# A change to a kernel

A Trainium2 kernel in raw Bass. Each change is traced through the code before it is run; then its result is given, and at the end why.

## The inputs

From the reference program:

~~~python
kernel_name = 'mk_conv_attn_hybrid_d4_conv_nhwc768_r4_2fae20'
~~~

The reference program's inputs, by name, type and shape:

~~~text
x: float32 [4, 16, 16, 192]
L0_conv_in_proj_w: float32 [192, 192]
L0_conv_conv_w: float32 [96, 1, 3, 3]
L0_conv_conv_b: float32 [96]
L0_conv_x_proj_w: float32 [4, 44, 96]
L0_conv_dt_projs_w: float32 [4, 96, 12]
L0_conv_dt_projs_b: float32 [4, 96]
L0_conv_A_logs: float32 [384, 16]
L0_conv_Ds: float32 [384]
L0_conv_out_norm_g: float32 [96]
L0_conv_out_norm_b: float32 [96]
L0_conv_out_proj_w: float32 [192, 96]
L1_conv_w_qkv: float32 [192, 576]
L1_conv_w_out: float32 [192, 192]
L2_attn_w_qkv: float32 [576, 192]
L2_attn_b_qkv: float32 [576]
L2_attn_w_proj: float32 [192, 192]
L2_attn_b_proj: float32 [192]
L2_attn_w_fc1: float32 [768, 192]
L2_attn_b_fc1: float32 [768]
L2_attn_w_fc2: float32 [192, 768]
L2_attn_b_fc2: float32 [192]
L2_attn_g1: float32 [192]
L2_attn_beta1: float32 [192]
L2_attn_g2: float32 [192]
L2_attn_beta2: float32 [192]
L2_attn_scales: float32 [13]
L2_ffn_gate_w: float32 [16, 192]
L2_ffn_w1: float32 [16, 512, 192]
L2_ffn_w2: float32 [16, 192, 512]
L2_ffn_w3: float32 [16, 512, 192]
L2_ffn_sw1: float32 [1024, 192]
L2_ffn_sw2: float32 [192, 1024]
L2_ffn_sw3: float32 [1024, 192]
L3_attn_w_qkv: float32 [192, 576]
L3_attn_b_qkv: float32 [576]
L3_attn_w_out: float32 [192, 192]
L3_attn_b_out: float32 [192]
L3_ffn_Wr: float32 [8, 192]
L3_ffn_Wi: float32 [8, 768, 192]
L3_ffn_bi: float32 [8, 768]
L3_ffn_Wo: float32 [8, 192, 768]
L3_ffn_bo: float32 [8, 192]
~~~

## The kernel

This version passes the check below. Parts that the changes do not touch are left out, as marked.

~~~python
import concourse.bass as bass
from concourse import mybir
from contextlib import ExitStack
F32 = mybir.dt.float32
BF16 = mybir.dt.bfloat16
F16 = mybir.dt.float16
I16 = mybir.dt.int16
I32 = mybir.dt.int32
U32 = mybir.dt.uint32
ALU = mybir.AluOpType
ACT = mybir.ActivationFunctionType
AX = mybir.AxisListType
ds = bass.ds
NB = 4
HW = 16
L = HW * HW
T = NB * L
C = 192
P = 128
# ... lines 20 to 27 left out
    def sb(self, name, shape, dt=F32):
        return self.stack.enter_context(self.nc.sbuf_tensor(name, shape, dt))
    def ps(self, name, shape, dt=F32):
# ... lines 31 to 52 left out
class GroupNorm:
    N = 2 * NB
    def __init__(self, ctx, pre, buffers=None):
        s = lambda n: ctx.sem(f"{pre}_{n}")
        self.stats, self.gmean, self.spread, self.gvar = s("gn_stats"), s("gn_gmean"), s("gn_spread"), s("gn_gvar")
        self.var, self.std, self.scale, self.out = s("gn_var"), s("gn_std"), s("gn_scale"), s("gn_out")
        sb = lambda n, sh: (buffers or ctx).sb(f"{pre}_{n}", sh)
# ... lines 60 to 66 left out
    def vector(self, v, src, dst, ps, ready, order=range(2 * NB)):
        N = self.N
        for i in range(N):
            h, b = divmod(i, NB)
# ... lines 71 to 76 left out
        v.tensor_copy(self.gm[:, :], ps[:, 0:N]).then_inc(self.spread, 1)
        v.wait_ge(self.spread, 1)
        v.tensor_tensor(self.d[:, :], self.mv[:, :, 0], self.gm[:, :], ALU.subtract).then_inc(self.spread, 1)
        v.wait_ge(self.spread, 2)
        v.tensor_tensor(self.e[:, :], self.d[:, :], self.d[:, :], ALU.mult).then_inc(self.spread, 1)
        v.wait_ge(self.spread, 3)
        v.tensor_tensor(self.e[:, :], self.e[:, :], self.mv[:, :, 1], ALU.add).then_inc(self.spread, 1)
# ... lines 84 to 86 left out
        v.reciprocal(self.rs[:, :], self.sd[:, :]).then_inc(self.scale, 1)
        v.wait_ge(self.scale, 1)
        for i in order:
            h, b = divmod(i, NB)
            v.tensor_scalar(dst[:, h, b * L:(b + 1) * L], src[:, h, b * L:(b + 1) * L],
                            self.gm[:, i:i + 1], self.rs[:, i:i + 1], ALU.subtract, ALU.mult).then_inc(self.out, 1)
    def tensor(self, pe, group, ps, ready=None):
# ... lines 94 to 98 left out
        pe.wait_ge(self.spread, 4)
# ... lines 100 to 103 left out
class LayerNorm:
# ... lines 105 to 111 left out
    def vector(self, v, use, src, dst, eps, ready=None):
# ... lines 113 to 124 left out
        v.reciprocal(self.rs[:, :], self.sd[:, :]).then_inc(self.rstd, 1)
# ... lines 126 to 141 left out
PR = NB * (HW + 1) + 2
# ... lines 143 to 149 left out
def scan_layer(nc, const, X, D):
    with ExitStack() as stack:
        ctx = Ctx(nc, stack)
# ... lines 153 to 171 left out
        ps = ctx.ps("ps_l1", [P, 8, BANK])
        d_dram = nc.dram_tensor("scan_d", (KD, DI, T), F32, kind="Internal").ap()
        S = lambda n: ctx.sem(f"l1_{n}")
# ... lines 175 to 191 left out
        turned, stats, var, std, rstd, normed, back, gate, res_ps, res = (
            S("turned"), S("stats"), S("var"), S("std"), S("rstd"), S("normed"), S("back"), S("gate"), S("res_ps"), S("res"))
# ... lines 194 to 209 left out
        before = inner.sb("before_f", [P, P])
        gn = GroupNorm(ctx, "l1", inner)
        padded_rows = pad[:, 0:NB * (HW + 1), :].rearrange("p (b r) w -> p b r w", r=HW + 1)
# ... lines 213 to 215 left out
        def images_of_tap(n, half):
            i, j = divmod(n, 3)
            rows = pad[:, i:i + NB * (HW + 1), j:j + HW].rearrange("p (b r) w -> p b r w", r=HW + 1)
            return rows[:, 2 * half:2 * half + 2, 0:HW, :]
        with nc.Block() as block:
            @block.sync
            def _(sp_):
# ... lines 223 to 225 left out
                for dst, src in ((w_in, "w_in"), (cw, "cw"), (cb, "cb"), (const["ident"], "ident"), (Dk, "Dk"), (gamma, "out_g"),
# ... lines 227 to 235 left out
                sp_.dma_start(const["scratch_x"].rearrange("(p n) c -> p n c", p=P),
                              const["zero"][:, :].unsqueeze(1).broadcast_to([P, SLOTS // P, XW])).then_inc(const["scratch_clear"], 16)
# ... lines 238 to 245 left out
            def _(v):
                gn.vector(v, xT, xn, ps[0:CH, 7, :], lambda e, i: e.wait_ge(loaded_xT[i // NB], 16),
# ... lines 248 to 250 left out
                v.tensor_copy(const["identb"][:, :], const["ident"][:, :]).then_inc(constants, 1)
                v.tensor_copy(const["identh"][:, :], const["ident"][:, :]).then_inc(constants, 1)
# ... lines 253 to 269 left out
                v.tensor_copy(const["before"][:, :], before[:, :]).then_inc(constants, 1)
            @block.scalar
            def _(act):
                gn.scalar(act)
                act.wait_ge(loaded_w, 112)
                for n in range(PTAPS):
                    at = TAPS - PTAPS + n
                    act.activation(diag[:, n, :], const["ident"][0:DI, 0:DI], ACT.Copy, scale=cw[:, at:at + 1]).then_inc(diagonal, 1)
                act.wait_ge(folded, 1)
                act.activation(W[:, :, :].rearrange("p k c -> p (k c)"), ps[0:DI, 6, 0:KD * DI], ACT.Copy).then_inc(folded_sb, 1)
                act.wait_ge(cleared, 1)
                for half in range(NHALF):
                    act.wait_ge(proj, half + 1)
                    act.activation(padded_rows[:, 2 * half:2 * half + 2, 1:1 + HW, 1:1 + HW],
                                   images(ps[0:DI, half, :]), ACT.Copy).then_inc(padded, 1)
                act.wait_ge(summed, 1)
                act.activation(diag[:, PTAPS, :], const["ident"][0:DI, 0:DI], ACT.Copy, scale=Dsum[:, 0:1]).then_inc(diagonal, 1)
# ... lines 287 to 289 left out
                act.activation(zg[:, :], zs[:, :], ACT.Copy, scale=gamma[:, 0:1]).then_inc(gated, 1)
                act.activation(zb[:, :], zs[:, :], ACT.Copy, scale=beta[:, 0:1]).then_inc(gated, 1)
# ... lines 292 to 349 left out
        with nc.Block() as block:
            @block.sync
            def _(sync):
# ... lines 353 to 355 left out
                def spread(n):
# ... lines 357 to 362 left out
                    sync.dma_start(d_sp[:, n % NSP, :], rows.unsqueeze(0).broadcast_to([NS, CG, T])).then_inc(spread_d[n % NSP], 16)
                store(0)
                for n in range(NSP):
                    spread(n)
                for i in range(1, KD):
                    store(i)
                for n in range(NSP, N):
# ... lines 370 to 376 left out
                    spread(n)
# ... lines 378 to 385 left out
            def _(v):
                v.tensor_copy(turned_images(xc[:, 1, :]), images(xc[:, 0, :])).then_inc(ordered, 1)
                v.wait_ge(q_loaded, 16)
                v.reciprocal(qw["rc"][:], qw["sc"][:]).then_inc(q_inverse, 1)
# ... lines 390 to 444 left out
                v.reciprocal(rs[:, :], sd[:, :]).then_inc(rstd, 1)
                v.wait_ge(rstd, 1)
                for t in range(NT):
                    v.tensor_scalar(yn[:, t, :], ps[:, t, 0:DI], mv[:, t, 0:1], rs[:, t:t + 1],
                                    ALU.subtract, ALU.mult).then_inc(normed, 1)
# ... lines 450 to 459 left out
            def _(act):
                def take(i, j):
                    act.wait_ge(bc_ps, 2 * i + j + 1)
                    act.activation((Bb, Cb)[j][:, ORDER[i], :], banks(4 + 2 * j, 6 + 2 * j), ACT.Copy).then_inc(bc_sb, 1)
                act.wait_ge(loaded_p, 64)
                for i, k in enumerate(ORDER):
# ... lines 466 to 473 left out
                    if i == 0:
                        act.activation(Am[:, :], Alog[:, :], ACT.Exp).then_inc(A_done, 1)
                        act.wait_ge(A_done, 1)
                        act.activation(Am[:, :], Am[:, :], ACT.Copy, scale=-1.0).then_inc(A_done, 1)
# ... lines 478 to 498 left out
                for n in range(N):
# ... lines 500 to 503 left out
                    if n % NG < 2:
                        at = 0 if forward(n) else L - 1
                        act.activation(dst[:, :, at:at + 1], const["zero"][:, 0:NB].unsqueeze(2), ACT.Copy).then_inc(started, 1)
# ... lines 507 to 514 left out
                    if n == STEPS + 1:
                        act.wait_ge(y_added, STEPS)
                        act.activation(ysum[:, 0, :], banks(6, 8, DI), ACT.Copy).then_inc(y_out, 1)
# ... lines 518 to 521 left out
            def _(pe):
# ... lines 523 to 551 left out
                def spread(n):
# ... lines 553 to 565 left out
                def add(n):
                    m = n % STEPS
                    if n < N - 1:
                        pe.wait_ge(weighted, n + 1)
                    for half in range(NHALF):
                        if n == N - 1:
                            pe.wait_ge(weighted_last, half + 1)
                        mm = pe.matmul(ps[0:DI, 6 + half, :], selT[:, n % NG, :], hC[:, n % 2, half * BANK:(half + 1) * BANK],
                                       start=(n == STEPS), stop=(m == STEPS - 1))
                        if half or n == N - 1:
                            mm.then_inc(y_added, 1)
                for n in range(N + 2):
                    if n < N:
                        spread(n)
# ... lines 580 to 586 left out
                for t in range(NT):
                    pe.wait_ge(y_out, 2 + t // 4)
                    pe.matmul(ps[:, t, 0:DI], tile(ysum[:, 1, :], t),
                              const["ident"][0:DI, 0:DI], start=True, stop=True).then_inc(turned, 1)
                for half in range(NHALF):
                    for t in range(4 * half, 4 * half + 4):
                        pe.wait_ge(normed, t + 1)
                        mm = pe.matmul(ps[0:DI, 4 * half, (t % 4) * P:(t % 4 + 1) * P], yn[:, t, :], const["ident"][:, :],
                                       start=True, stop=True)
                    mm.then_inc(back, 1)
                for t in range(NT):
                    pe.wait_ge(gate, t // 4 + 1)
                    mm = pe.matmul(ps[:, (1, 2, 3, 5)[t // 2], (t % 2) * C:(t % 2 + 1) * C], tile(gt, t), w_out[:, :],
                                   start=True, stop=True)
                    if t % 2:
                        mm.then_inc(res_ps, 1)
        ctx.clear()
NH = 12
HE = 16
HG = 4
HK = 7
QT = L // P
KN = 11 * HW
PAIR = 6 * HE
NG3 = NH // HG
VPAD = 3 * 32
def neighbour_layer(nc, K, X, D):
    with ExitStack() as stack:
        ctx = Ctx(nc, stack)
        xT = ctx.sb("n_xT", [CH, 2, T])
        xn = ctx.sb("n_xn", [CH, 2, T])
        group = ctx.sb("n_group", [CH, CH])
        wqk = ctx.sb("n_wqk", [CH, 2, 4 * CH])
        wv = ctx.sb("n_wv", [CH, 2, C])
        wo = ctx.sb("n_wo", [P, 3, C])
        picks = ctx.sb("n_picks", [CH, 18, PAIR], F16)
        spread = ctx.sb("n_spread", [P, P])
        hi = ctx.sb("n_hi", [CH, 4, T], F16)
        lo = ctx.sb("n_lo", [CH, 4, T], F16)
        Q = ctx.sb("n_Q", [P, NH, T], F16)
        Kp = ctx.sb("n_K", [P, NH // 2, T], F16)
        V = ctx.sb("n_V", [P, VPAD + NT * NH * P])
        nm = ctx.sb("n_nm", [P, 2, QT, NH])
# ... lines 630 to 636 stand in the diff
        S = lambda n: ctx.sem(f"l2_{n}")
        loaded, masked, x_turned, x_sb, cleared = S("loaded"), S("masked"), S("x_turned"), S("x_sb"), S("cleared")
        proj, high, split, v_proj, v_sb = S("proj"), S("high"), S("split"), S("v_proj"), S("v_sb")
# ... lines 640 to 652 stand in the diff
            @block.sync
            def _(sync):
                for dst, src in ((group, "group"), (wqk, "n_wqk"), (wv, "n_wv"), (picks, "n_picks"), (spread, "n_spread"), (wo, "n_wo")):
                    sync.dma_start(dst[:], D[src]).then_inc(loaded, 16)
                sync.dma_start(Q[PAIR:P, :, :], D["n_qmask"].unsqueeze(1).broadcast_to([P - PAIR, NH, T])).then_inc(masked, 16)
                sync.dma_start(Kp[PAIR:P, :, :], D["n_kmask"].unsqueeze(1).broadcast_to([P - PAIR, NH // 2, T])).then_inc(masked, 16)
            @block.gpsimd
            def _(pool):
                pool.memset(V[:, :], 0.0).then_inc(cleared, 1)
                pool.memset(nmT[:], 0.0).then_inc(cleared, 1)
                pool.wait_ge(cleared, 1)
                pool.memset(values(0, NT)[:, :, HE:HE + 1], 1.0).then_inc(cleared, 1)
            @block.vector
            def _(v):
                gn.vector(v, xT, xn, ps[0:CH, 7, :], lambda e, i: e.wait_ge(x_sb, 2 * NHALF))
                def low(i):
                    half, o = i // 4, ORDER[i % 4]
                    at = slice(half * BANK, (half + 1) * BANK)
                    v.wait_ge(high, i + 1)
                    v.scalar_tensor_tensor(lo[:, o, at], ps[0:CH, i if i < 4 else 2 + i % 2, :], QS if o < 2 else 1.0, hi[:, o, at],
                                           ALU.mult, ALU.subtract).then_inc(split, 1)
                def take(u):
                    half, j = divmod(u, UNITS)
                    at = slice(half * BANK, (half + 1) * BANK)
                    dst = Kp[0:PAIR, j // 3, at] if j % 3 == 0 else Q[0:PAIR, 2 * (j // 3) + j % 3 - 1, at]
                    v.wait_ge(picked, u + 1)
                    v.tensor_copy(dst, ps[0:PAIR, 4 + u % 4, :]).then_inc(picked_vec, 1)
                def top(n):
                    b, h = divmod(n, NH)
                    v.wait_ge(scores, n + 1)
                    v.tensor_reduce(nm[:, b % 2, :, h], ps[:, n % 2, 0:QT * KN].rearrange("p (q k) -> p q k", q=QT), AX.X, ALU.max,
                                    negate=True).then_inc(peak, 1)
                def take_tops(b):
                    v.wait_ge(nm_turned, b + 1)
                    if b == 0:
                        v.wait_ge(cleared, 2)
# ... lines 689 to 702 stand in the diff
                                    ps[:, 4, 0:2 * C].rearrange("p (t c) -> p t c", t=2), ALU.add).then_inc(added, 1)
                for i in range(4):
                    low(i)
                for u in range(1, UNITS, 2):
                    take(u)
                for h in range(NH):
                    top(h)
                    if h < 4:
                        low(4 + h)
                    elif h < 10:
                        for u in range(UNITS + 3 * (h - 4), UNITS + 3 * (h - 3)):
                            if u % 2:
                                take(u)
                take_tops(0)
                for n in range(LAST):
                    b, h = divmod(n, NH)
# ... lines 719 to 730 stand in the diff
                    act.wait_ge(x_turned, n + 1)
                    act.activation(xT[:, n % 2, (n // 2) * BANK:(n // 2 + 1) * BANK], ps[0:CH, n, :], ACT.Copy).then_inc(x_sb, 1)
                gn.scalar(act)
                def take_high(i):
                    half, o = i // 4, ORDER[i % 4]
                    act.wait_ge(proj, i + 1)
                    act.activation(hi[:, o, half * BANK:(half + 1) * BANK], ps[0:CH, i if i < 4 else 2 + i % 2, :], ACT.Copy,
                                   scale=QS if o < 2 else 1.0).then_inc(high, 1)
                def take(u):
                    half, j = divmod(u, UNITS)
                    at = slice(half * BANK, (half + 1) * BANK)
                    dst = Kp[0:PAIR, j // 3, at] if j % 3 == 0 else Q[0:PAIR, 2 * (j // 3) + j % 3 - 1, at]
                    act.wait_ge(picked, u + 1)
                    act.activation(dst, ps[0:PAIR, 4 + u % 4, :], ACT.Copy).then_inc(picked_act, 1)
                def exponentials(n):
                    act.wait_ge(scored, n + 1)
                    if n >= 3:
                        act.wait_ge(summed, n - 2)
                    act.activation(PT[:, n % 3, :, :].rearrange("p k q -> p (k q)"), ps[:, 2 + n % 2, 0:2 * KN], ACT.Exp).then_inc(expd, 1)
                def take_output(n):
                    act.wait_ge(summed, HG * (n + 1))
                    if n >= 2:
                        act.wait_ge(normed, n - 1)
                    act.activation(OTr[:, n % 2, :], ps[:, 5 + n % 2, 0:L], ACT.Copy).then_inc(o_sb, 1)
                for i in range(4):
                    take_high(i)
                for u in range(0, UNITS, 2):
                    take(u)
                act.wait_ge(cleared, 1)
                for n in range(NT // 2):
                    act.wait_ge(v_proj, n + 1)
                    act.activation(values(2 * n, 2 * n + 2)[:, :, 0:HE], ps[:, n, 0:2 * C].rearrange("p (x e) -> p x e", e=HE), ACT.Copy
                                   ).then_inc(v_sb, 1)
                for h in range(NH):
                    if h < 4:
                        take_high(4 + h)
                    elif h < 10:
# ... lines 768 to 778 stand in the diff
                    for t in range(4):
                        mm = pe.transpose(ps[0:CH, n, t * P:(t + 1) * P],
                                          X[:, (n // 2) * 4 + t, (n % 2) * CH:(n % 2 + 1) * CH], K["ident"][:, :])
                    mm.then_inc(x_turned, 1)
                pe.wait_ge(loaded, 96)
                gn.tensor(pe, group, ps[0:CH, 7, :])
                pe.wait_ge(gn.out, 8)
                def project(i):
                    half, o = i // 4, ORDER[i % 4]
                    if i >= 6:
                        pe.wait_ge(split, i - 1)
                    elif i >= 4:
                        pe.wait_ge(v_sb, i - 1)
                    for c in range(2):
                        mm = pe.matmul(ps[0:CH, i if i < 4 else 2 + i % 2, :], wqk[:, c, o * CH:(o + 1) * CH],
                                       xn[:, c, half * BANK:(half + 1) * BANK], start=(c == 0), stop=(c == 1))
                    mm.then_inc(proj, 1)
                def pick(u):
                    half, j = divmod(u, UNITS)
                    pair, role = divmod(j, 3)
                    chunk, at = divmod(pair, 3)
                    pe.wait_ge(split, 4 * half + 2 * chunk + 2)
                    if u >= 4:
                        pe.wait_ge(picked_vec if u % 2 else picked_act, (u - 4) // 2 + 1)
                    col = 2 * at if role == 0 else 6 + 2 * (2 * at + role - 1)
                    src = chunk + (2 if role == 0 else 0)
                    span = slice(half * BANK, (half + 1) * BANK)
                    out = ps[0:PAIR, 4 + u % 4, :]
                    pe.matmul(out, picks[:, col, :], hi[:, src, span], start=True, stop=False)
                    pe.matmul(out, picks[:, col + 1, :], lo[:, src, span], start=False, stop=True).then_inc(picked, 1)
                def score(n):
                    b, h = divmod(n, NH)
                    if h % 2 == 0 and b % 2 == 0:
                        u = UNITS * (b // 2) + 3 * (h // 2) + 2
# ... lines 813 to 823 left out
                def turn_tops(b):
                    pe.wait_ge(peak, NH * (b + 1))
                    if b == 0:
                        pe.wait_ge(picked_act, UNITS)
                    pe.wait_ge(added, max(b - 1, 0))
                    for q in range(QT):
                        mm = pe.transpose(ps[0:NH, 4, q * P:(q + 1) * P], nm[:, b % 2, q, :], K["ident"][:, :])
                    mm.then_inc(nm_turned, 1)
                def score_turned(n):
                    b, h = divmod(n, NH)
                    if h == 0:
                        pe.wait_ge(nm_sb, b + 1)
                    if n < 2:
                        pe.wait_ge(split, 7 + n)
                    else:
                        pe.wait_ge(expd, n - 1)
                    for k in range(QT):
                        out = ps[:, 2 + n % 2, k * KN:(k + 1) * KN]
                        pe.matmul(out, Kp[:, h // 2, b * L + k * P:b * L + (k + 1) * P], Q[:, h, qspan(b, k)], start=True, stop=False)
                        mm = pe.matmul(out, K["identh"][:, h:h + 1].broadcast_to([P, P]), nmT[:, b % 2, k * (L - KN):k * (L - KN) + KN],
                                       start=False, stop=True)
                    mm.then_inc(scored, 1)
                def output(n):
                    b, h = divmod(n, NH)
                    n4, s = divmod(n, HG)
                    bank = ps[:, 5 + n4 % 2, 0:L]
                    if s == 0:
                        if n4 >= 2:
                            pe.wait_ge(o_sb, n4 - 1)
                        elif n4 == 0:
                            pe.wait_ge(cleared, 3)
                        pe.matmul(bank, K["zero"][:, 0:P], K["zero"][:, 0:L], start=True, stop=False)
                    pe.wait_ge(expd, n + 1)
                    for k in range(QT):
                        at = VPAD + ((2 * b + k) * NH + h) * P - 32 * s
# ... lines 859 to 868 stand in the diff
                    pe.wait_ge(nm_sb, min(b + 2, NB))
                    for t in range(2):
                        for g in range(NG3):
                            mm = pe.matmul(ps[:, 4, t * C:(t + 1) * C], OT[:, b % 2, g, t * P:(t + 1) * P], wo[:, g, :],
                                           start=(g == 0), stop=(g == NG3 - 1))
                    mm.then_inc(o_proj, 1)
                for i in range(4):
                    project(i)
                for u in range(UNITS):
                    pick(u)
                for n in range(NT // 2):
                    pe.wait_ge(split, n + 1)
                    for t in (2 * n, 2 * n + 1):
                        for c in range(2):
                            mm = pe.matmul(ps[:, n, (t % 2) * C:(t % 2 + 1) * C], xn[:, c, t * P:(t + 1) * P], wv[:, c, :],
                                           start=(c == 0), stop=(c == 1))
                    mm.then_inc(v_proj, 1)
                for h in range(NH):
                    score(h)
                    if h < 4:
                        project(4 + h)
                    elif h < 10:
                        for u in range(UNITS + 3 * (h - 4), UNITS + 3 * (h - 3)):
                            pick(u)
                turn_tops(0)
                for n in range(LAST):
                    b, h = divmod(n, NH)
                    if b + 1 < NB and h < NH // 2:
                        score((b + 1) * NH + 2 * h)
                        score((b + 1) * NH + 2 * h + 1)
                    if n < HEADS:
# ... lines 900 to 911 stand in the diff
EXP_N = 30
CENTRE = 1536.0
(S_N1, S_WQKV, S_QKV, S_ATTN, S_WPROJ, S_SV, S_R1, S_N2, S_WFC1, S_ACT, S_WFC2, S_M2, S_R2) = range(13)
(K_QKV, K_ATTN, K_X0, K_BI, K_CI, K_INV, K_QB, K_CLAMP, K_XC, K_PROJ, K_FC1, K_FC2, K_T0, K_T1, K_CENTRE, K_FLOOR, K_SQUARE) = range(17)
def quantised_layer(nc, K, X, D, ln):
    with ExitStack() as stack:
        ctx = Ctx(nc, stack)
        sc, rc, wqk, wv, wp, w1, w2 = (K["q"][n] for n in ("sc", "rc", "wqk", "wv", "wp", "w1", "w2"))
        U = ctx.sb("q_U", [P, NT, C])
        N = ctx.sb("q_N", [P, NT, C])
        Ni = ctx.sb("q_Ni", [P, NT, C], BF16)
        nh = ctx.sb("q_nh", [CH, 2, T], F16)
        nT = ctx.sb("q_nT", [CH, 2, T], BF16)
        kf = ctx.sb("q_kf", [P, 17])
        cols = ctx.sb("q_cols", [CH, 2, 2])
        rows = ctx.sb("q_rows", [P, 5, C])
        bqk = ctx.sb("q_bqk", [P, 6])
        b1 = ctx.sb("q_b1", [P, FT])
        XI = ctx.sb("q_XI", [P, P], F16)
        st = ctx.sb("q_st", [P, NT, 6])
        mv = ctx.sb("q_mv", [P, NT, 2])
        sd = ctx.sb("q_sd", [P, NT])
        rs = ctx.sb("q_rs", [P, 2, NT])
        qh = ctx.sb("q_qh", [P, 4, BANK], F16)
        qk = ctx.sb("q_qk", [P, 6 * T], BF16)
        qkb = ctx.sb("q_qkb", [P, 6, L], BF16)
        vh = ctx.sb("q_vh", [P, 2, 2 * C], F16)
        vi = ctx.sb("q_vi", [P, NT * C], BF16)
        lt = ctx.sb("q_lt", [P, 2, QT, L], F16)
        nm = ctx.sb("q_nm", [P, 2, QT])
        xi = ctx.sb("q_xi", [P, 2, QT, L], F16)
        qi = ctx.sb("q_qi", [P, 2, QT * L], F16)
        e2 = ctx.sb("q_e2", [P, 2, QT, L], I16)
# ... lines 945 to 952 left out
        OT = ctx.sb("q_OT", [CH, 2, T])
# ... lines 954 to 956 left out
        ps = ctx.ps("ps_l3", [P, 8, BANK])
        S = lambda n: ctx.sem(f"l3_{n}")
        loaded, vec, constants, scaled, stats, var, std, normed, turned_n, centred, n_ready, n_part = (
            S("loaded"), S("vec"), S("constants"), S("scaled"), S("stats"), S("var"), S("std"), S("normed"), S("turned_n"),
# ... lines 961 to 972 left out
        identb = K["identb"]
        flat = lambda a: a[:, :, :].rearrange("p a b -> p (a b)")
        Os_flat = flat(Os)
        HEADS = NB * NH
        GROUP = NH // 2
        LAG = 10
        STEPS = HEADS + LAG + 2
# ... lines 980 to 982 left out
        with nc.Block() as block:
# ... lines 984 to 988 left out
            def _(pool):
# ... lines 990 to 995 left out
                for h in range(HEADS):
# ... lines 997 to 1001 left out
                    if h % HG == HG - 1 and h < HEADS - NH:
                        pool.wait_ge(scores, h + 1)
                        take(h // NH + 1, h % NH // HG)
            @block.vector
            def _(v):
# ... lines 1007 to 1026 left out
                step(v.reciprocal(rs[:, 0, :], sd[:, :]))
# ... lines 1028 to 1031 left out
                step(v.reciprocal(rs[:, 1, :], sd[:, :]))
                step(v.tensor_tensor(rs[:, 1, :], rs[:, 1, :], rs[:, 0, :], ALU.mult))
                for t in range(NT):
                    v.tensor_scalar(N[:, t, :], X[:, t, :], mv[:, t, 0:1], rs[:, 1, t:t + 1], ALU.subtract, ALU.mult).then_inc(normed, 1)
# ... lines 1036 to 1059 left out
                step(v.reciprocal(k(K_INV), k(K_X0)))
# ... lines 1061 to 1064 left out
                v.tensor_scalar(XI[:, :], K["ident"][:, :], k(K_XC), -1.0, ALU.mult, ALU.mult).then_inc(constants, 1)
# ... lines 1066 to 1070 left out
                def values(n):
# ... lines 1072 to 1074 left out
                    v.scalar_tensor_tensor(vh[:, n % 2, :].rearrange("p (t c) -> p t c", t=2), ps[:, LATE[n], 0:2 * C].rearrange("p (t c) -> p t c", t=2),
                                           k(K_QKV), rows[:, 2, :].unsqueeze(1).broadcast_to([P, 2, C]), ALU.mult, ALU.add).then_inc(v_steps, 1)
# ... lines 1077 to 1106 left out
                def factors(j):
# ... lines 1108 to 1112 left out
                    step(v.reciprocal(f0[:, at], sf))
# ... lines 1114 to 1119 left out
                for n in range(STEPS):
                    if n < HEADS:
                        start(n)
                    if 0 <= n - LAG - 1 < HEADS:
                        take_turned(n - LAG - 1)
                    if 0 <= n - 2 < HEADS:
# ... lines 1126 to 1138 left out
                v.wait_ge(factor, 2 * NB)
# ... lines 1140 to 1142 left out
                def row(i):
                    return rows[:, i, :].unsqueeze(1).broadcast_to([P, NT, C])
# ... lines 1145 to 1151 left out
                for n in range(NT // 2):
                    v.wait_ge(o_proj, n + 1)
                    step(v.scalar_tensor_tensor(pj[:, 2 * n * C:2 * (n + 1) * C].rearrange("p (t c) -> p t c", c=C),
                                                ps[:, n, 0:2 * C].rearrange("p (t c) -> p t c", c=C), k(K_PROJ),
                                                rows[:, 3, :].unsqueeze(1).broadcast_to([P, 2, C]), ALU.mult, ALU.add))
# ... lines 1157 to 1186 left out
            def _(act):
# ... lines 1188 to 1231 left out
                def take_sums(b):
                    act.wait_ge(summed, (b + 1) * NH)
                    act.activation(Os_flat[:, b * QT * C:(b + 1) * QT * C], ps[:, 4, 0:QT * C], ACT.Copy).then_inc(o_sb, 1)
                act.wait_ge(constants, 1)
                shift(0)
                for n in range(STEPS):
                    if n + 1 < HEADS:
# ... lines 1239 to 1241 left out
                    if 0 <= n - LAG < HEADS:
                        weigh(n - LAG)
                    if 0 <= n - 1 < HEADS:
                        squares(n - 1)
                    if n < HEADS:
# ... lines 1247 to 1249 left out
                take_sums(NB - 1)
                for n in range(2 * NHALF):
                    act.wait_ge(o_turned, n + 1)
                    act.activation(OT[:, n % 2, (n // 2) * BANK:(n // 2 + 1) * BANK], ps[0:CH, 4 + n, :], ACT.Copy).then_inc(oT_sb, 1)
                ln.scalar(act, 0)
                for c in range(2):
                    act.wait_ge(turned2, c + 1)
                    act.activation(nT[:, c, :], ps[0:CH, 6 + c, :].bitcast(BF16), ACT.Copy).then_inc(n_sb2, 1)
# ... lines 1258 to 1263 left out
            def _(pe):
                for half in range(NHALF):
                    for t in range(4 * half, 4 * half + 4):
                        pe.wait_ge(normed, t + 1)
                        for c in range(2):
                            mm = pe.transpose(ps[0:CH, 4 + 2 * half + c, (t % 4) * P:(t % 4 + 1) * P], N[:, t, c * CH:(c + 1) * CH],
                                              K["ident"][:, :])
                            if t % 4 == 3:
                                mm.then_inc(turned_n, 1)
                pe.wait_ge(K["q"]["quantised"], 20)
# ... lines 1274 to 1297 left out
                def score(h):
                    group = h % NH // HG
# ... lines 1300 to 1303 left out
                    if h % HG == 0:
                        pe.wait_ge(taken, h // NH * 6 + 2 * group + 2)
                    at = slice(32 * (h % HG), 32 * (h % HG) + HE)
# ... lines 1307 to 1310 left out
                def turn(g):
# ... lines 1312 to 1316 left out
                    for kt in range(QT):
                        for q in range(QT):
                            mm = pe.transpose(ps[:, 2 + g % 2, 0:L].bitcast(F16)[:, kt * L + q * P:kt * L + (q + 1) * P],
                                              pi[:, g % 2, q, kt * P:(kt + 1) * P], K["identh"][:, :])
                    mm.then_inc(turned, 1)
                def remainder(r):
# ... lines 1323 to 1325 left out
                    pe.matmul(ps[:, 5 + r % 2, :], K["identh"][:, :], xi[:, r % 2, :, :].rearrange("p q k -> p (q k)"), start=True, stop=False)
# ... lines 1327 to 1341 left out
                for n in range(STEPS):
                    if n + 1 < HEADS:
                        score(n + 1)
                    if 0 <= n - LAG - 1 < HEADS:
                        turn(n - LAG - 1)
                    if 0 <= n - 1 < HEADS:
                        remainder(n - 1)
                    if 0 <= n - LAG - 2 < HEADS:
# ... lines 1350 to 1354 left out
                pe.wait_ge(o_sb, NB)
                for n in range(2 * NHALF):
                    half, c = divmod(n, 2)
                    for t in range(4):
                        mm = pe.transpose(ps[0:CH, 4 + n, t * P:(t + 1) * P], Os[:, 4 * half + t, c * CH:(c + 1) * CH], K["ident"][:, :])
                    mm.then_inc(o_turned, 1)
                pe.wait_ge(oT_sb, 2 * NHALF)
                for t in range(NT):
                    for c in range(2):
                        mm = pe.matmul(ps[:, t // 2, (t % 2) * C:(t % 2 + 1) * C], OT[:, c, t * P:(t + 1) * P], wp[:, c * C:(c + 1) * C],
# ... lines 1365 to 1391 left out
class Turned:
    def __init__(self, ctx):
        self.turned, self.copied = ctx.sem("uT_turned"), ctx.sem("uT_copied")
    def tensor(self, pe, use, ln, ln_use, U, ps, ident):
        for n in range(4):
            for t in range(4):
                ln.done(pe, ln_use, (n // 2) * 4 + t)
                mm = pe.transpose(ps[0:CH, n, t * P:(t + 1) * P], U[:, (n // 2) * 4 + t, (n % 2) * CH:(n % 2 + 1) * CH],
                                  ident[:, :])
            mm.then_inc(self.turned, 1)
    def scalar(self, act, use, uT, ps):
        for n in range(4):
            act.wait_ge(self.turned, 4 * use + n + 1)
            act.activation(uT[:, n % 2, (n // 2) * BANK:(n // 2 + 1) * BANK], ps[0:CH, n, :], ACT.Copy).then_inc(self.copied, 1)
# ... lines 1406 to 1419 left out
def expert_layer(nc, K, X, D, ln, pre, use, routed, tiles, gated, out=None):
# ... lines 1421 to 1448 left out
    with ExitStack() as stack:
        ctx = Ctx(nc, stack)
# ... lines 1451 to 1499 left out
        ps = ctx.ps(f"ps_{pre}", [P, 8, BANK])
        half_bank = lambda n: ps[:, n, 0:PARTS_X * P].bitcast(F16)
        S = lambda n: ctx.sem(f"{pre}_{n}")
# ... lines 1503 to 1520 left out
        with nc.Block() as block:
            @block.sync
            def _(sync):
# ... lines 1524 to 1544 left out
                def load_rows(n):
# ... lines 1546 to 1549 left out
                    sync.dma_start(xg[n % 3][:, :, :], K["scratch_x"][n * BS:(n + 1) * BS, :].rearrange("(i p) c -> p i c", p=P)
                                   ).then_inc(x_in[n % 3], 16)
                def store(n):
                    sync.wait_ge(taken, n + 1)
                    sync.dma_start(K["scratch_y"][n * BS:(n + 1) * BS, :].rearrange("(i p) c -> p i c", p=P),
# ... lines 1555 to 1576 left out
            def _(pool):
# ... lines 1578 to 1587 left out
                def scatter(n):
                    j, t = divmod(n, NT)
                    if n == 0:
                        pool.wait_ge(K["scratch_clear"], 16)
# ... lines 1592 to 1594 left out
                    pool.indirect_dma_start(out=K["scratch_x"][:, :],
                                            out_offset=bass.IndirectOffsetOnAxis(ap=slot[:, n:n + 1], axis=0),
                                            in_=U16[:, t, :], in_offset=None).then_inc(scattered, 16)
                def gather(t, j):
# ... lines 1599 to 1601 left out
                    pool.indirect_dma_start(out=got[:, t, j, :], out_offset=None, in_=K["scratch_y"][:, :],
# ... lines 1603 to 1618 left out
            def _(v):
# ... lines 1620 to 1666 left out
                spread = lambda a: a.unsqueeze(2).broadcast_to([P, NT, routed])
                if gated:
                    step(v.tensor_reduce(mx[:, :], lp, AX.X, ALU.max))
                    step(v.tensor_tensor(lg[:], lp, spread(mx[:, :]), ALU.subtract))
                    v.wait_ge(route_act, 1)
                    step(v.tensor_reduce(mx[:, :], lg[:], AX.X, ALU.add))
                    step(v.reciprocal(mx[:, :], mx[:, :]))
                    step(v.tensor_tensor(lg[:], lg[:], spread(mx[:, :]), ALU.mult))
# ... lines 1675 to 1684 left out
                grid = iota[:, :].unsqueeze(1).broadcast_to([P, NT, routed])
                for j in range(2):
                    step(v.tensor_tensor(pick[:, j, :, :], grid, bestf[:, :, j:j + 1].broadcast_to([P, NT, routed]), ALU.is_equal))
# ... lines 1688 to 1691 left out
                else:
# ... lines 1693 to 1695 left out
                    step(v.reciprocal(wts[:, :, 0], wts[:, :, 0]))
# ... lines 1697 to 1709 left out
                over_experts = lambda a: a[:, :].unsqueeze(1).broadcast_to([P, NT, routed])
# ... lines 1711 to 1713 left out
                step(v.tensor_tensor(tmp[:], pick[:], place[:].unsqueeze(1).broadcast_to([P, 2, NT, routed]), ALU.mult))
                step(v.tensor_reduce(slotf[:], tmp[:], AX.X, ALU.add))
                v.tensor_copy(slot[:, :], slotf[:].rearrange("p j t -> p (j t)")).then_inc(placed, 1)
                step(v.tensor_tensor(past[:], upto[:, :].unsqueeze(1).broadcast_to([P, OVER, routed]),
                                     iota[:, 0:OVER].unsqueeze(2).broadcast_to([P, OVER, routed]), ALU.is_le))
# ... lines 1719 to 1721 left out
                if not gated:
                    split_up(0)
                    step(v.tensor_tensor(comb[:], pick[:, 0, :, :], wts[:, :, 0:1].broadcast_to([P, NT, routed]), ALU.mult))
                    step(v.tensor_tensor(tmp[:, 0, :, :], pick[:, 1, :, :], wts[:, :, 1:2].broadcast_to([P, NT, routed]), ALU.mult))
# ... lines 1726 to 1768 left out
            def _(act):
                def split_up(w):
# ... lines 1771 to 1774 left out
                    act.activation(wa_hi[a][:, :], st_a[w % NST][:, :], ACT.Copy, scale=WS).then_inc(hi_ab, 1)
                    act.activation(wb_hi[a][:, :], st_b[w % NST][:, :], ACT.Copy, scale=WS).then_inc(hi_ab, 1)
                def split_down(w):
# ... lines 1778 to 1781 left out
                    act.activation(wd_hi[a][:, :], st_d[w % NST][:, :], ACT.Copy, scale=WS).then_inc(hi_d, 1)
                ln.scalar(act, use)
                act.wait_ge(loaded, 64 if gated else 80)
                act.activation(ga[:, 0, :], ga_f[:, :], ACT.Copy, scale=WS).then_inc(gate_hi, 1)
                act.activation(gb[:, 0, :], gb_f[:, :], ACT.Copy, scale=WS).then_inc(gate_hi, 1)
                for n in range(2):
                    at = slice(n * NT // 2, (n + 1) * NT // 2)
                    ln.done(act, use, (n + 1) * NT // 2 - 1)
                    act.activation(U16[:, at, 0:CA], U[:, at, 0:CA], ACT.Copy, scale=XS).then_inc(row_hi, 1)
                    act.activation(U16[:, at, 2 * CA:C + CA], U[:, at, CA:C], ACT.Copy, scale=XS).then_inc(row_hi, 1)
                for q in (0, 2):
                    act.wait_ge(dense_turned, q + 1)
                    act.activation(xd[:, q, :, :].rearrange("p a t -> p (a t)"), half_bank(q), ACT.Copy).then_inc(dense_sb, 1)
# ... lines 1795 to 1801 left out
                def turn_rows(b):
# ... lines 1803 to 1806 left out
                    act.activation(xt[n % 2][:, :, :].rearrange("p a t -> p (a t)"), half_bank(4 + n % 2), ACT.Copy).then_inc(turned_sb, 1)
                def take(b):
# ... lines 1809 to 1812 left out
                    act.activation(o_sb[:, n % 2, :, :], ps[:, 6 + b % 2, :].rearrange("p (i c) -> p i c", i=2)[:, :, 0:C], ACT.Copy,
# ... lines 1814 to 1841 left out
            def _(pe):
                for q in range(4):
                    pe.wait_ge(row_lo, 2 * (q // 2 + 1))
                    pe.wait_ge(row_hi, 2 * (q // 2 + 1))
                    for part in range(PARTS_X):
                        for i in range(2):
                            mm = pe.transpose(half_bank(q)[:, part * BS + i * P:part * BS + (i + 1) * P],
                                              U16[:, 2 * q + i, part * P:(part + 1) * P], K["identh"][:, :])
# ... lines 1850 to 1862 left out
                def turn(b):
# ... lines 1864 to 1867 left out
                    for part in range(PARTS_X):
                        for i in range(2):
                            mm = pe.transpose(half_bank(4 + n % 2)[:, part * BS + i * P:part * BS + (i + 1) * P],
                                              xg[n % 3][:, i, part * P:(part + 1) * P], K["identh"][:, :])
# ... lines 1872 to 1916 left out
                def rank():
# ... lines 1918 to 1920 left out
                    pe.matmul(ps[:, 7, 0:NR], K["before"][:, :], flat, start=True, stop=False)
                    for t in range(NT - 1):
                        pe.matmul(ps[:, 7, at(t + 1)].rearrange("p (t e) -> p t e", e=routed), K["all"][:, :],
                                  both[:, t, :].unsqueeze(1).broadcast_to([P, NT - 1 - t, routed]), start=False, stop=(t == NT - 2))
                    for t in range(NT):
                        mm = pe.matmul(ps[:, 5, 0:routed], K["all"][:, :], both[:, t, :], start=(t == 0), stop=(t == NT - 1))
# ... lines 1927 to 1930 left out
                if not gated:
                    pe.wait_ge(picked, 2)
                    for t in range(NT):
                        mm = pe.transpose(ps[0:routed, t // 4, (t % 4) * P:(t % 4 + 1) * P], comb[:, t, :], K["ident"][:, :])
# ... lines 1935 to 1956 left out
def attention_layer(nc, K, X, D, ln, tr, use):
    with ExitStack() as stack:
        ctx = Ctx(nc, stack)
# ... lines 1960 to 1974 left out
        OT = ctx.sb("a_OT", [CH, 2, 2, L])
        ps = ctx.ps("ps_l5", [P, 8, BANK])
        S = lambda n: ctx.sem(f"l5_{n}")
        loaded, biased, proj, evac, vals, v_sb = S("loaded"), S("biased"), S("proj"), S("evac"), S("vals"), S("v_sb")
        scores, peak, expd, norm, normed, turned, turned_sb, out_ps, out_sb, res_ps, res = (
            S("scores"), S("peak"), S("expd"), S("norm"), S("normed"), S("turned"), S("turned_sb"), S("out_ps"), S("out_sb"),
            S("res_ps"), S("res"))
        with nc.Block() as block:
# ... lines 1983 to 1988 left out
            def _(v):
# ... lines 1990 to 1992 left out
                v.tensor_tensor(X[:], X[:], rows[:, 1, :].unsqueeze(1).broadcast_to([P, NT, C]), ALU.add).then_inc(biased, 1)
                v.tensor_scalar(bqk[:, 0:2], bqk[:, 0:2], C ** -0.5, None, ALU.mult).then_inc(biased, 1)
                for q in range(NT // 2):
                    v.wait_ge(vals, q + 1)
                    v.tensor_tensor(vt[:, 2 * q:2 * q + 2, :], ps[:, 4 + q, 0:2 * C].rearrange("p (a c) -> p a c", a=2),
                                    rows[:, 0, :].unsqueeze(1).broadcast_to([P, 2, C]), ALU.add).then_inc(v_sb, 1)
                v.wait_ge(biased, 2)
                for n in range(NB + 3):
                    if n < NB:
# ... lines 2002 to 2005 left out
                    if 1 <= n <= NB:
                        b = n - 1
                        v.wait_ge(expd, 2 * b + 2)
                        v.reciprocal(rs[:, 2 * b:2 * b + 2], sums[:, 2 * b:2 * b + 2]).then_inc(norm, 1)
# ... lines 2010 to 2012 left out
                        for q in range(QT):
                            v.tensor_scalar(Pn[:, b % 2, q, :], Pr[:, b % 2, q, :], rs[:, 2 * b + q:2 * b + q + 1], None,
                                            ALU.mult).then_inc(normed, 1)
# ... lines 2016 to 2025 left out
            def _(act):
# ... lines 2027 to 2035 left out
                for n in range(NB + 2):
                    if n < NB:
                        b = n
                        act.wait_ge(peak, b + 1)
                        if b >= 2:
                            act.wait_ge(normed, 2 * b - 2)
# ... lines 2042 to 2045 left out
                    if n >= 2:
# ... lines 2047 to 2050 left out
                        act.activation(OT[:, b % 2, :, :], ps[0:CH, 4 + b % 2, :].rearrange("p (c t) -> p c t", c=2),
                                       ACT.Copy).then_inc(out_sb, 1)
            @block.tensor
            def _(pe):
                tr.tensor(pe, use - 2, ln, use, U, ps, K["ident"])
# ... lines 2056 to 2074 left out
                for n in range(NB + 3):
                    if n < NB:
# ... lines 2077 to 2084 left out
                    if 1 <= n <= NB:
                        b = n - 1
                        pe.wait_ge(normed, 2 * b + 2)
                        if b >= 2:
                            pe.wait_ge(turned_sb, b - 1)
                        for k in range(QT):
                            for q in range(QT):
                                mm = pe.transpose(ps[:, 2 + b % 2, k * L + q * P:k * L + (q + 1) * P],
                                                  Pn[:, b % 2, q, k * P:(k + 1) * P], K["ident"][:, :])
                        mm.then_inc(turned, 1)
                    if 2 <= n <= NB + 1:
# ... lines 2096 to 2104 left out
                    if n >= 3:
# ... lines 2106 to 2109 left out
                        for q in range(QT):
                            for c in range(2):
                                mm = pe.matmul(ps[:, 6 + b % 2, q * C:(q + 1) * C], OT[:, b % 2, c, q * P:(q + 1) * P], wo[:, c, :],
# ... lines 2113 to 2115 left out
def program(nc, D, out):
    with ExitStack() as stack:
        ctx = Ctx(nc, stack)
        X = ctx.sb("X", [P, NT, C])
        K = {"ident": ctx.sb("ident", [P, P]), "identb": ctx.sb("identb", [P, P], BF16), "identh": ctx.sb("identh", [P, P], F16),
             "before": ctx.sb("before", [P, P], BF16), "all": ctx.sb("all", [P, P], BF16),
# ... lines 2122 to 2128 left out
        scan_layer(nc, K, X, D)
        if LAYERS > 1:
            neighbour_layer(nc, K, X, D)
        ln = LayerNorm(ctx)
        tr = Turned(ctx)
        if LAYERS > 2:
            quantised_layer(nc, K, X, D, ln)
        if LAYERS > 3:
            expert_layer(nc, K, X, D, ln, "m", 1, 16, 4, True)
        if LAYERS > 4:
            attention_layer(nc, K, X, D, ln, tr, 2)
        if LAYERS > 5:
            expert_layer(nc, K, X, D, ln, "g", 3, 8, 6, False, out)
def _layouts(i):
# ... lines 2143 to 2164 left out
    def padded_heads(w):
        z = np.zeros((C, 3, HG, 32), w.dtype)
        z[..., :HE] = w.reshape(C, 3, HG, HE)
# ... lines 2168 to 2196 left out
    z = np.zeros((2, 3, HG, 32), bq.dtype)
    z[..., :HE] = bq[:2 * C].reshape(2, 3, HG, HE)
# ... lines 2199 to 2237 left out
    o["ident"] = f(np.eye(P))
# ... lines 2239 to 2247 left out
def kernel(**inputs):
# ... lines 2249 to 2258 left out
    return r.results[0]["out"].reshape(NB, HW, HW, C)
~~~

## The check

Each version is built for the chip and then run in the instruction-level simulator with its race detector on. The run must end, and the outputs must be finite and agree with the reference within bounds. A version can fail by a data race, a semaphore race, a deadlock, NaN or inf, wrong values, a read of memory that it has not written, or a refusal by the build. The simulator fills memory that was never written with NaN and refuses most reads of bytes that still belong to an earlier tile. The race detector takes semaphore waits and drains, with what follows from them, as order. Queue order serves between TensorE's matmuls and transposes, except in the row-tile case below; on another engine it does not order a compute instruction's write after an earlier compute instruction's read, whatever the distance. It also counts as data races, when nothing orders them, two engines on one PSUM bank and 32-partition quadrant, reads included; two matmuls from different row tiles of one tiling mode into one bank and quadrant; and two Pool instructions in which different Q7 cores both read or both write the same 16 partitions, the cores being counted from each operand's start partition. A wait on an engine's compute instruction covers its earlier compute instructions. Most reads of SBUF or PSUM bytes last written under another tensor's name are refused, padding included.

## Change 1, to the kernel above

~~~diff
--- before.py
+++ after.py
@@ -630,7 +630,8 @@
         nmT = ctx.sb("n_nmT", [P, 2, L], F16)
         PT = ctx.sb("n_PT", [P, 3, 2, KN])
         OTr = ctx.sb("n_OTr", [P, 2, L])
-        rec = ctx.sb("n_rec", [P, 2, L])
+        inv = ctx.sb("n_inv", [P, 2, QT, HG])
+        rec = ctx.sb("n_rec", [P, 2, QT, P])
         OT = ctx.sb("n_OT", [P, 2, NG3, L])
         gn = GroupNorm(ctx, "l2")
         ps = ctx.ps("ps_l2", [P, 8, BANK])
@@ -640,13 +641,14 @@
         picked, picked_act, picked_vec = S("picked"), S("picked_act"), S("picked_vec")
         scores, peak, nm_turned, nm_sb, scored, expd, summed = (
             S("scores"), S("peak"), S("nm_turned"), S("nm_sb"), S("scored"), S("expd"), S("summed"))
+        sums_turned, widened = S("sums_turned"), S("widened")
         o_sb, bc, inverse, normed, o_proj, added = S("o_sb"), S("bc"), S("inverse"), S("normed"), S("o_proj"), S("added")
         QS = HE ** -0.5
         ORDER = (0, 2, 1, 3)
         UNITS = 3 * NH // 2
         HEADS = NB * NH
         GROUPS = NB * NG3
-        LAST = HEADS + 6
+        LAST = HEADS + 9
         values = lambda t0, t1: V[:, VPAD + t0 * NH * P:VPAD + t1 * NH * P].rearrange("p (x c) -> p x c", c=P)
         qspan = lambda b, k: slice(b * L + k * (L - KN), b * L + k * (L - KN) + KN)
         with nc.Block() as block:
@@ -689,14 +691,15 @@
                     if b >= 2:
                         v.wait_ge(scored, NH * (b - 1))
                     v.tensor_copy(nmT[0:NH, b % 2, :], ps[0:NH, 4, 0:L]).then_inc(nm_sb, 1)
+                def invert(n):
+                    v.wait_ge(sums_turned, n + 1)
+                    v.reciprocal(inv[:, n % 2, :, :], ps[:, 7, 0:QT * HG].rearrange("p (q s) -> p q s", q=QT)).then_inc(inverse, 1)
                 def normalise(n):
                     b, g = divmod(n, NG3)
                     v.wait_ge(bc, n + 1)
-                    v.reciprocal(rec[:, n % 2, :], ps[:, 7, 0:L]).then_inc(inverse, 1)
-                    v.wait_ge(inverse, n + 1)
                     if b >= 2:
                         v.wait_ge(o_proj, b - 1)
-                    v.tensor_tensor(OT[:, b % 2, g, :], OTr[:, n % 2, :], rec[:, n % 2, :], ALU.mult).then_inc(normed, 1)
+                    v.tensor_tensor(OT[:, b % 2, g, :], OTr[:, n % 2, :], ps[:, 7, 0:L], ALU.mult).then_inc(normed, 1)
                 def add(b):
                     v.wait_ge(o_proj, b + 1)
                     v.tensor_tensor(X[:, 2 * b:2 * b + 2, :], X[:, 2 * b:2 * b + 2, :],
@@ -719,12 +722,14 @@
                     if b + 1 < NB and h < NH // 2:
                         top((b + 1) * NH + 2 * h)
                         top((b + 1) * NH + 2 * h + 1)
-                    if b + 1 < NB and h == 7:
+                    if b + 1 < NB and h == 9:
                         take_tops(b + 1)
                     if n >= 6 and (n - 6) % HG == 0 and (n - 6) // HG < GROUPS:
-                        normalise((n - 6) // HG)
-                    if n >= 17 and (n - 17) % NH == 0:
-                        add((n - 17) // NH)
+                        invert((n - 6) // HG)
+                    if n >= 9 and (n - 9) % HG == 0 and (n - 9) // HG < GROUPS:
+                        normalise((n - 9) // HG)
+                    if n >= 20 and (n - 20) % NH == 0:
+                        add((n - 20) // NH)
             @block.scalar
             def _(act):
                 for n in range(2 * NHALF):
@@ -768,11 +773,20 @@
                         for u in range(UNITS + 3 * (h - 4), UNITS + 3 * (h - 3)):
                             if u % 2 == 0:
                                 take(u)
+                def widen(n):
+                    act.wait_ge(inverse, n + 1)
+                    if n >= 2:
+                        act.wait_ge(bc, n - 1)
+                    act.activation(rec[:, n % 2, :, :].rearrange("p q (s w) -> p (q s) w", s=HG),
+                                   inv[:, n % 2, :, :].rearrange("p q s -> p (q s)").unsqueeze(2).broadcast_to([P, QT * HG, P // HG]),
+                                   ACT.Copy).then_inc(widened, 1)
                 for n in range(LAST):
                     if n < HEADS:
                         exponentials(n)
                     if n >= 5 and (n - 5) % HG == 0 and (n - 5) // HG < GROUPS:
                         take_output((n - 5) // HG)
+                    if n >= 7 and (n - 7) % HG == 0 and (n - 7) // HG < GROUPS:
+                        widen((n - 7) // HG)
             @block.tensor
             def _(pe):
                 for n in range(2 * NHALF):
@@ -859,10 +873,18 @@
                         mm = pe.matmul(bank[:, k * (L - KN):k * (L - KN) + KN], V[:, at:at + P], PT[:, n % 3, k, :],
                                        start=False, stop=(s == HG - 1 and k == QT - 1))
                     mm.then_inc(summed, 1)
-                def spread_sums(n):
+                def turn_sums(n):
                     pe.wait_ge(o_sb, n + 1)
-                    pe.wait_ge(inverse, n)
-                    pe.matmul(ps[:, 7, 0:L], spread[:, :], OTr[:, n % 2, :], start=True, stop=True).then_inc(bc, 1)
+                    pe.wait_ge(normed, n)
+                    for q in range(QT):
+                        mm = pe.matmul(ps[:, 7, q * HG:(q + 1) * HG], OTr[:, n % 2, q * P:(q + 1) * P],
+                                       spread[:, :].rearrange("p (s w) -> p s w", w=P // HG)[:, :, 0], start=True, stop=True)
+                    mm.then_inc(sums_turned, 1)
+                def spread_inverse(n):
+                    pe.wait_ge(widened, n + 1)
+                    for q in range(QT):
+                        mm = pe.matmul(ps[:, 7, q * P:(q + 1) * P], rec[:, n % 2, q, :], K["ident"][:, :], start=True, stop=True)
+                    mm.then_inc(bc, 1)
                 def project_out(b):
                     pe.wait_ge(normed, NG3 * (b + 1))
                     pe.wait_ge(added, b)
@@ -900,12 +922,14 @@
                         score_turned(n)
                     if 2 <= n < HEADS + 2:
                         output(n - 2)
-                    if b + 1 < NB and h == 7:
+                    if b + 1 < NB and h == 9:
                         turn_tops(b + 1)
                     if n >= 6 and (n - 6) % HG == 0 and (n - 6) // HG < GROUPS:
-                        spread_sums((n - 6) // HG)
-                    if n >= 16 and (n - 16) % NH == 0:
-                        project_out((n - 16) // NH)
+                        turn_sums((n - 6) // HG)
+                    if n >= 9 and (n - 9) % HG == 0 and (n - 9) // HG < GROUPS:
+                        spread_inverse((n - 9) // HG)
+                    if n >= 19 and (n - 19) % NH == 0:
+                        project_out((n - 19) // NH)
         ctx.clear()
 FF = 4 * C
 FT = FF // P
~~~

### Trace

1. Hunks in order.
 - Buffers: `inv` [P,2,2,4] is new; `rec` changes from [P,2,L] to [P,2,QT,P], the same 2048 bytes per partition.
 - Semaphores: `sums_turned` and `widened` are new; `LAST` goes from 54 to 57.
 - Vector: `invert` reads bank 7 columns 0:8 and increments `inverse`. `normalise` multiplies by bank 7 directly and increments `normed`.
 - Vector schedule: `take_tops` h 7→9, `invert` at n=6+4k, `normalise` at 9+4k, `add` at 20+12b.
 - Scalar: `widen` at 7+4k writes `rec` and increments `widened`.
 - Tensor: `turn_sums` at 6+4k writes bank 7 columns 0:8 (`sums_turned`); `spread_inverse` at 9+4k writes bank 7 columns 0:256 (`bc`).
 - Tensor schedule: `turn_tops` h 7→9, `project_out` at 19+12b.

2. Constants: HEADS=48, GROUPS=12, NG3=3, HG=4, QT=2, L=256. Last trips: `turn_sums`/`invert` 50, `take_output` 49, `widen` 51, `spread_inverse`/`normalise` 53, `project_out` 19,31,43,55, `add` 20,32,44,56. All fall below 57, with 12 groups and 4 batches each.

3. Do the values agree? `turn_sums` gives out[token,s] = Σp OTr[p,token]·spread[p,32s]. The old matmul gave row m the sum Σp spread[p,m]·OTr[p,·], so row 32s, which holds head s's first value, had to carry head s's sum. The n_spread layout is left out, but that old use fixes column 32s. `widen` sets rec[token,q,32s+w]=inv[token,q,s]. `spread_inverse` with the identity gives out[m,t]=rec[t,q,m], the inverse for head m//32 at token t. Multiplying by `OTr[:, n % 2, :]` restores the old quotient, up to rounding. The values match.

4. Operand legality. The moving operand `spread...[:, :, 0]` is [128,4], step 32, fp32 in SBUF. The stationary `OTr` slice is 128×128. In `normalise` only one tensor input is PSUM, and the Trainium skill allows VectorE at most one such input. The `widen` output merges q (step 128) with s (4 steps of 32), which is one uniform step; its input repeats with step 0 on a read. The PSUM outputs are fp32 within one bank. Nothing here is disallowed.

5. Does the second `start=True` in bank 7 harm the first half? In `turn_sums`, q=1 clears the bits over the bank; the Trainium skill says that clears bits and not data, and nothing accumulates after q=0. `spread_inverse` has the same form. Both halves stay intact.

6. Bank 7, first trip. Its earlier users are group norm and pick units with u%4=3, which the vector engine reads. `turn_sums(0)` waits `o_sb` 1, which follows `summed` 4, `expd`, `scored` and `nm_sb` 1. `take_tops(0)` raises `nm_sb` after all vector `take` calls, and a wait covers the engine's earlier instructions. Old readers have finished.

7. Bank 7, general trip n. PE writes the sums after `pe.wait_ge(normed, n)`, so `normalise(n-1)` has read. `invert(n)` waits `sums_turned` n+1. PE overwrites in `spread_inverse(n)` after `widened` n+1, which follows `inverse` n+1, set by the completed read. `normalise(n)` waits `bc` n+1. The removed `inverse` wait in `turn_sums` is replaced by `normed`, which is the later read. PE and the vector engine alternate strictly, so there is no bank collision.

8. `inv` slot reuse: can `invert(2)` overwrite inv[0] while `widen(0)` reads? `invert(2)` waits `sums_turned` 3. That matmul is at PE trip 14, after `spread_inverse(0)` at trip 9, which waited `widened` 1. PE matmuls complete in program order and the wait precedes issue, so the read is over.

9. `rec` slot reuse: `widen(n)` waits `bc` n-1 for n≥2, which is `spread_inverse(n-2)` complete. Only `spread_inverse` increments `bc`. Widen(2) needs bc≥1, exactly group 0. The index is right.

10. `OTr` reuse: `take_output(n)` waits `normed` n-1, so `normalise(n-2)` has finished. Has `turn_sums(n-2)` finished reading as well? `normalise(n-2)` waited `bc` n-1, a PE increment issued after `turn_sums(n-2)`. And `normalise` reads `OTr` with no direct `o_sb` wait: `bc` comes after PE's `pe.wait_ge(o_sb, n + 1)`. Both follow transitively.

11. `OT` and bank 4. `normalise` of batch b≥2 waits `o_proj` b-1, covering `project_out(b-2)`'s read of the same half. `project_out(b)` needs `normed` 3(b+1); `normalise(3b+2)` sits at trip 12b+17 and `project_out` at 12b+19. It also waits `added` b and `nm_sb` min(b+2,4); `take_tops(b+1)` is at 12b+9. Does the move to h==9 matter? `turn_tops(b+1)` at 12b+9 waits `added` b, given by `add(b-1)` at 12b+8, itself fed by `project_out(b-1)` at 12b+7. Had h stayed 7, the `turn_tops` wait would come ahead of its `add`; at 9 it follows.

12. Deadlock, middle group n=4. PE 22 `turn_sums(4)` needs `o_sb` 5: ACT 21, which needs `summed` 20 from PE 21 (output of head 19). It also needs `normed` 4: vector 21, needing `bc` 4 from PE 21. `invert(4)` is vector 22. ACT 23 first runs exponentials(23), needing `scored` 24 from PE 23 and `summed` 21 from PE 22, then `widen(4)` needing `inverse` 5 and `bc` 3. PE 25 needs `widened` 5. Each need points to an earlier place.
 In trip 33 (b=2, h=9), PE does `turn_tops(3)` then `spread_inverse(6)`, and vector does `take_tops(3)` then `normalise(6)`, in matching order. `score_turned` at trip 36 needs `nm_sb` 4 from vector 33. For the tops, scores come first in PE's trip and tops first in vector's. The waits inside `score` are left out, but its order against `top` is unchanged.

13. Tail: group 11 runs 49, 50, 50, 51, 53, 53, then `project_out(3)` 55 with `normed` 12, and `add(3)` 56. `exponentials` and `score_turned` stop at HEADS. Nothing waits past the final counts.

14. Never-written reads: all of inv[n%2] is written by one reciprocal, `rec` by all 8×32 columns, bank 7 0:256 by two matmuls. `spread` and the identity are loaded long before. Space grows by 64 bytes per partition. Two semaphores join through `ctx.sem`, as the others do.

15. Weighing: the riskiest new access is PE's overwrite of bank 7 within a group and between groups. It is closed by `pe.wait_ge(widened, n + 1)` and `pe.wait_ge(normed, n)`. What remains is a builder dislike of the combined rearrange in `widen`, which nothing printed suggests. The forecast is a pass.

Verdict before the run: it passes the check (chance of passing: 92 in 100).

### Result

The version passed the check. It also gave the right result on a Trainium2 chip.

## Why change 1 passed

A near version deadlocked:

~~~text
DeadlockException: Deadlock detected!
simulate(): machine quiescent with 9 timeline(s) still parked — deadlock:
  Core 0: DVE waits for PE, PE waits for DVE.
  Core 0: DVE is stuck at I-2055 (EventSemaphore, just before kernel.py:693): l2_nm_turned (Sem193) is 2 and must be >= 3. PE I-2954 (Matmult, kernel.py:844) would add 1, but comes 1 instruction after I-2953, where PE is stuck; 1 more instruction would add to it.
  Core 0: PE is stuck at I-2953 (Matmult, kernel.py:844): l2_added (Sem205) is 0 and must be >= 1. DVE I-2058 (TensorTensor, kernel.py:705) would add 1, but comes 2 instructions after I-2055, where DVE is stuck; 3 more instructions would add to it.
[cut]
~~~

From that version to this one:

~~~diff
--- before.py
+++ after.py
@@ -723,5 +723,5 @@
                         top((b + 1) * NH + 2 * h)
                         top((b + 1) * NH + 2 * h + 1)
-                    if b + 1 < NB and h == 7:
+                    if b + 1 < NB and h == 9:
                         take_tops(b + 1)
                     if n >= 6 and (n - 6) % HG == 0 and (n - 6) // HG < GROUPS:
@@ -923,5 +923,5 @@
                     if 2 <= n < HEADS + 2:
                         output(n - 2)
-                    if b + 1 < NB and h == 7:
+                    if b + 1 < NB and h == 9:
                         turn_tops(b + 1)
                     if n >= 6 and (n - 6) % HG == 0 and (n - 6) // HG < GROUPS:
~~~

The tightest place is the order of `turn_tops(b + 1)` and `add(b - 1)`, which share bank 4. `turn_tops(b)` holds `pe.wait_ge(added, max(b - 1, 0))`, so `turn_tops(2)` needs `added` 1, which `add(0)` gives. `add(0)` in turn needs `o_proj` 1 from `project_out(0)`.

The longer sums chain moved `project_out(0)` to trip 19 and `add(0)` to trip 20. With `h == 7`, `turn_tops(2)` and `take_tops(2)` also stood in trip 19. On PE `turn_tops` comes before `project_out` in the trip; on DVE `take_tops(2)` comes before `add(0)`.

The message shows this cycle: DVE wants `l2_nm_turned` 3 and has 2, while PE wants `l2_added` 1 and has 0. The increments that would release them lie behind the two stuck instructions. The rule, from the code and the message, is that a wait must not need an increment queued, on its own or the other engine, behind an instruction that waits for it.

`if b + 1 < NB and h == 9:` on both engines puts the pair in trip 21, after trips 19 and 20. In the kernel before the change, `h == 7` was safe because `project_out(0)` stood at trip 16 and `add(0)` at 17, both before 19.

The trace in hindsight. Step 11 decided it: it put `add(b-1)` at 12b+8, `project_out(b-1)` at 12b+7 and `turn_tops(b+1)` at 12b+9, which for b=1 is 20, 19 and 21, and it foretold that h 7 would put the wait ahead of its `add`. The near run bears that out. Step 12's trip walk for group 4 also recounts right. 

Step 3 inferred the left-out contents of `n_spread` from the old matmul, and step 12 left the waits inside `score` unseen. The pass, with the right result on the chip, settles the values question and the doubt in step 15 about the combined rearrange in `widen`.

To carry over. When a change lengthens a software-pipelined chain across two in-order engines and so shifts its last stages by some trips, recompute the trip of every other stage that waits on those stages' semaphores, and check that each such wait still comes after the increments it needs on both engines.
